# Row placement for the expert scatter: index production moved from GpSimd to VectorE

A Trainium2 kernel in raw Bass, reviewed for correctness before it was run.

## The reference

~~~python
import numpy as np
import jax
import jax.numpy as jnp
def _softmax(x, axis=-1):
    return jax.nn.softmax(x, axis=axis)
def _gelu(x):
    return jax.nn.gelu(x, approximate=True)
def _silu(x):
    return jax.nn.silu(x)
def _sigmoid(x):
    return jax.nn.sigmoid(x)
def _layernorm(x, axis=-1, eps=1e-05):
    m = jnp.mean(x, axis=axis, keepdims=True)
    v = jnp.var(x, axis=axis, keepdims=True)
    return (x - m) / jnp.sqrt(v + eps)
def _scatter_add(tgt, idx, src, axis=0):
    return tgt.at[idx].add(src)
def _segment_sum(src, seg, n):
    return jax.ops.segment_sum(src, seg, n)
kernel_name = 'mk_macaron_d1_jaxref_r8_043eac'
def setup_inputs(seed: int=0):
    np.random.seed(seed)
    _w = jnp.asarray
    def _L0_attn_setup():
        import jax, jax.numpy as jnp
        import numpy as np
        from jax import lax
        N_EMBD = 128
        N_HEAD = 16
        HEAD_DIM = N_EMBD // N_HEAD
        EPS = 1e-06
        B, T = (4, 256)
        def _feature_map(x):
            return jax.nn.elu(x) + 1.0
        key = jax.random.key(seed)
        ks = jax.random.split(key, 5)
        scale = 1.0 / np.sqrt(N_EMBD)
        return {'x': jax.random.normal(ks[0], (B, T, N_EMBD), jnp.float32), 'W_attn': jax.random.normal(ks[1], (N_EMBD, 3 * N_EMBD), jnp.float32) * scale, 'b_attn': jax.random.normal(ks[2], (3 * N_EMBD,), jnp.float32) * 0.01, 'W_proj': jax.random.normal(ks[3], (N_EMBD, N_EMBD), jnp.float32) * scale, 'b_proj': jax.random.normal(ks[4], (N_EMBD,), jnp.float32) * 0.01}
    _L0_attn_in = _L0_attn_setup()
    def _L0_ffn_setup():
        import jax, jax.numpy as jnp
        import numpy as np
        B, S = (4, 64)
        H = 128
        I = 352
        E = 8
        K = 2
        IS = 176
        key = jax.random.key(seed)
        ks = jax.random.split(key, 8)
        def init(k, shape, fan_in):
            return (jax.random.normal(k, shape, jnp.float32) / np.sqrt(fan_in)).astype(jnp.float32)
        return {'hidden_states': jax.random.normal(ks[0], (B, S, H), jnp.float32), 'gate_w': init(ks[1], (H, E), H), 'Wg': init(ks[2], (E, H, I), H), 'Wu': init(ks[3], (E, H, I), H), 'Wd': init(ks[4], (E, I, H), I), 'Sg': init(ks[5], (H, IS), H), 'Su': init(ks[6], (H, IS), H), 'Sd': init(ks[7], (IS, H), IS)}
    _L0_ffn_in = _L0_ffn_setup()
    _d = {'L0_attn_x': _L0_attn_in['x'], 'L0_attn_W_attn': _L0_attn_in['W_attn'], 'L0_attn_b_attn': _L0_attn_in['b_attn'], 'L0_attn_W_proj': _L0_attn_in['W_proj'], 'L0_attn_b_proj': _L0_attn_in['b_proj'], 'L0_ffn_gate_w': _L0_ffn_in['gate_w'], 'L0_ffn_Wg': _L0_ffn_in['Wg'], 'L0_ffn_Wu': _L0_ffn_in['Wu'], 'L0_ffn_Wd': _L0_ffn_in['Wd'], 'L0_ffn_Sg': _L0_ffn_in['Sg'], 'L0_ffn_Su': _L0_ffn_in['Su'], 'L0_ffn_Sd': _L0_ffn_in['Sd']}
    _x0 = _d['L0_attn_x']
    _d['L0_attn_x'] = jax.random.normal(jax.random.fold_in(jax.random.key(seed), 1), (32, 256, 128), dtype=_x0.dtype)
    del _x0
    return _d
def reference(L0_attn_x, L0_attn_W_attn, L0_attn_b_attn, L0_attn_W_proj, L0_attn_b_proj, L0_ffn_gate_w, L0_ffn_Wg, L0_ffn_Wu, L0_ffn_Wd, L0_ffn_Sg, L0_ffn_Su, L0_ffn_Sd):
    def _L0_attn_ref(x, W_attn, b_attn, W_proj, b_proj):
        import jax, jax.numpy as jnp
        import numpy as np
        from jax import lax
        N_EMBD = 128
        N_HEAD = 16
        HEAD_DIM = N_EMBD // N_HEAD
        EPS = 1e-06
        B, T = (4, 256)
        def _feature_map(x):
            return jax.nn.elu(x) + 1.0
        Bb, Tt, C = x.shape
        qkv = x @ W_attn + b_attn
        q, k, v = jnp.split(qkv, 3, axis=-1)
        def to_heads(t):
            return t.reshape(Bb, Tt, N_HEAD, HEAD_DIM).transpose(1, 0, 2, 3)
        q = _feature_map(to_heads(q))
        k = _feature_map(to_heads(k))
        v = to_heads(v)
        def step(carry, inp):
            kv, ksum = carry
            qt, kt, vt = inp
            kv = kv + kt[..., :, None] * vt[..., None, :]
            ksum = ksum + kt
            num = jnp.einsum('bhi,bhij->bhj', qt, kv)
            den = jnp.einsum('bhi,bhi->bh', qt, ksum)[..., None] + EPS
            return ((kv, ksum), num / den)
        init = (jnp.zeros((Bb, N_HEAD, HEAD_DIM, HEAD_DIM), x.dtype), jnp.zeros((Bb, N_HEAD, HEAD_DIM), x.dtype))
        _, y = lax.scan(step, init, (q, k, v))
        y = y.transpose(1, 0, 2, 3).reshape(Bb, Tt, C)
        return y @ W_proj + b_proj
    def _L0_ffn_ref(hidden_states, gate_w, Wg, Wu, Wd, Sg, Su, Sd):
        import jax, jax.numpy as jnp
        import numpy as np
        B, S = (4, 64)
        H = 128
        I = 352
        E = 8
        K = 2
        IS = 176
        b, s, h = hidden_states.shape
        x = hidden_states.reshape(-1, h)
        T = x.shape[0]
        logits = x @ gate_w
        top_v, top_i = jax.lax.top_k(logits, K)
        top_p = jax.nn.softmax(top_v, axis=-1)
        combine = jnp.zeros((T, E), x.dtype).at[jnp.arange(T)[:, None], top_i].add(top_p)
        g = jnp.einsum('th,ehi->tei', x, Wg)
        u = jnp.einsum('th,ehi->tei', x, Wu)
        d = jnp.einsum('tei,eih->teh', jax.nn.silu(g) * u, Wd)
        expert_out = jnp.einsum('te,teh->th', combine, d)
        shared = jax.nn.silu(x @ Sg) * (x @ Su) @ Sd
        return (expert_out + shared).reshape(b, s, h)
    x = L0_attn_x
    x = x + 0.5 * _L0_ffn_ref(_layernorm(x, axis=-1), L0_ffn_gate_w, L0_ffn_Wg, L0_ffn_Wu, L0_ffn_Wd, L0_ffn_Sg, L0_ffn_Su, L0_ffn_Sd)
    x = x + _L0_attn_ref(_layernorm(x, axis=-1), L0_attn_W_attn, L0_attn_b_attn, L0_attn_W_proj, L0_attn_b_proj)
    x = x + 0.5 * _L0_ffn_ref(_layernorm(x, axis=-1), L0_ffn_gate_w, L0_ffn_Wg, L0_ffn_Wu, L0_ffn_Wd, L0_ffn_Sg, L0_ffn_Su, L0_ffn_Sd)
    return x
_drawn_inputs = setup_inputs
def setup_inputs(seed=0):
    import zlib
    import numpy as np
    out = dict(_drawn_inputs(seed))
    spreads = {}
    factors = {'L0_attn_b_attn': 3.526, 'L0_attn_b_proj': 3.795}
    for name, (base, spread) in spreads.items():
        noise = np.random.default_rng([zlib.crc32(name.encode()), seed]).standard_normal(out[name].shape)
        drawn = base * np.exp(spread * noise) if base else spread * noise
        out[name] = jnp.asarray(drawn.astype(out[name].dtype))
    for name, factor in factors.items():
        out[name] = (out[name] * factor).astype(out[name].dtype)
    return out
~~~

## The kernel before

This version passed the check below.

Parts that the change does not touch are left out, as marked.

~~~python
from contextlib import ExitStack
import concourse.bass as bass
from concourse import mybir
F32, F16, I32, U32 = mybir.dt.float32, mybir.dt.float16, mybir.dt.int32, mybir.dt.uint32
ALU = mybir.AluOpType
ACT = mybir.ActivationFunctionType
AX = mybir.AxisListType
P = 128
D = 128
E = 8
K = 2
FI = 352
FS = 176
B, S = 32, 256
T = B * S
TILE = P
NJ = 4
GT = NJ * TILE
NG = T // GT
HEADS, HD = 16, 8
BLK = 256
HALVES = BLK // P
NBLK = T * K // BLK + E
NC = 3
FP = NC * P
SC = 2
UNITS = SC * 2
SW = FS // SC
REGION = T + BLK
ROWS = E * REGION + E * BLK
WORDS = 130
NOTOK = float(1 << 20)
SX, SWT, SH, SY, SBIAS = 10, 8, 2, 4, 10
EPS_LN, EPS_DEN = 1e-5, 1e-6
VD = HD + 1
KVW = HEADS * HD * VD
PHASES = 5
LAST = 4
def macaron(nc, x, w_attn, b_attn, w_proj, b_proj, gate_w, wg, wu, wd, sg, su, sd, out):
    ctx = ExitStack()
    with ctx:
        def sb(name, shape, dt=F32):
            return ctx.enter_context(nc.sbuf_tensor(name, shape, dt))
        def ps(name, shape, dt=F32):
            return ctx.enter_context(nc.psum_tensor(name, shape, dt))
        def sem(name):
            return ctx.enter_context(nc.semaphore(name))
        routed = nc.dram_tensor("routed_rows", (ROWS, WORDS), F32).ap()
        result = nc.dram_tensor("expert_results", (K * T, D), F32).ap()
        X = sb("X", [P, T // P * D])
        PR = sb("PR", [P, NG * NJ * K])
        WG = sb("WG", [P, 2, E * FP], F16)
        WU = sb("WU", [P, 2, E * FP], F16)
        WD = sb("WD", [P, 2, E * NC * D], F16)
        GW = sb("GW", [P, 2, E], F16)
        SGW = sb("SGW", [P, 2, FS], F16)
        SUW = sb("SUW", [P, 2, FS], F16)
        SDW = sb("SDW", [P, 2, SC * D], F16)
        AW = sb("AW", [P, 2, 3 * D], F16)
        PW = sb("PW", [P, 2, D], F16)
        WSIZE = E * NC * D
        space = sb("space", [P, 3 * WSIZE])
        expert_w = [space[:, w * WSIZE:(w + 1) * WSIZE] for w in range(3)]
        taken = [0]
        def reused(pattern, **sizes):
            n, at = 1, taken[0]
            for size in sizes.values():
                n *= size
            taken[0] += n
            return space[:, at:at + n].rearrange(pattern, **sizes)
        small_w = sb("small_w", [P, 2 * FS + SC * D + 4 * D + E])
        bias_f = sb("bias_f", [P, 4 * D])
        bias_l = sb("bias_l", [P, 4 * D], F16)
        bias = sb("bias", [P, 4 * D], F16)
        rows_a = sb("rows_a", [P, P], F16)
        rows_p = sb("rows_p", [P, P], F16)
        ident = sb("ident", [P, P], F16)
        before = sb("before", [P, P], F16)
        ones16 = sb("ones16", [P, P], F16)
        upto = sb("upto", [P, P])
        ones32 = sb("ones32", [P, P])
        expert_no = sb("expert_no", [P, NJ, E])
        block_no = sb("block_no", [P, NBLK])
        base = sb("base", [P, E])
        base_i = sb("base_i", [P, E], I32)
        region0 = sb("region0", [P, E])
        pad_rows = sb("pad_rows", [P, HALVES, WORDS])
        xn = sb("xn", [P, 2, NJ, D])
        stats = sb("stats", [P, 2, NJ, 6])
        mv = sb("mv", [P, 2, NJ, 2])
        var = sb("var", [P, 2, NJ])
        rstd = sb("rstd", [P, 2, NJ])
        shift = sb("shift", [P, 2, NJ])
        newton = sb("newton", [P, 2, NJ])
        row = [sb(f"row{u}", [P, NJ, WORDS]) for u in range(2)]
        xT = [sb(f"xT{u}", [P, 2, GT], F16) for u in range(2)]
        lg = sb("lg", [P, NJ, E])
        top = sb("top", [P, NJ, E])
        which = sb("which", [P, NJ, E], U32)
        margin = sb("margin", [P, NJ])
        pick = sb("pick", [P, K, NJ, E])
        chosen = sb("chosen", [P, NJ, E], F16)
        posb = sb("posb", [P, NJ, E])
        pk = sb("pk", [P, K, NJ, E])
        th = sb("th", [P, NJ])
        dstf = [sb(f"dstf{u}", [P, K, NJ]) for u in range(2)]
        dstc = sb("dstc", [P, K, NJ])
        idx = [sb(f"idx{u}", [P, K, NJ], U32) for u in range(2)]
        ssil = sb("ssil", [SW, SC, GT])
        sh32 = sb("sh32", [SW, SC, GT])
        shT = sb("shT", [SW, 2, SC, GT], F16)
        nb = sb("nb", [P, E])
        nbi = sb("nbi", [P, E], I32)
        cum = sb("cum", [P, E])
        past = sb("past", [P, NBLK, E])
        eb = sb("eb", [P, NBLK])
        startb = sb("startb", [P, NBLK])
        rowf = sb("rowf", [P, NBLK])
        row_i = sb("row_i", [P, NBLK], I32)
        exp_i = sb("exp_i", [P, NBLK], I32)
        xe = [sb(f"xe{u}", [P, HALVES, WORDS]) for u in range(2)]
        eT = [sb(f"eT{u}", [P, 2, BLK], F16) for u in range(2)]
        esil = [sb(f"esil{u}", [P, NC * BLK]) for u in range(2)]
        eh32 = [sb(f"eh32{u}", [P, NC * BLK]) for u in range(2)]
        ehT = [sb(f"ehT{u}", [P, 2, NC, BLK], F16) for u in range(2)]
        ey = [sb(f"ey{u}", [P, HALVES, D]) for u in range(2)]
        second = sb("second", [P, 2, HALVES])
        places = sb("places", [P, NBLK * HALVES])
        eidx = [sb(f"eidx{u}", [P, HALVES], U32) for u in range(2)]
        carrier = sb("carrier", [P, 2])
        Y = [reused("p (k j d) -> p k j d", k=K, j=NJ, d=D) for u in range(2)]
        YL = [space[:, u * K * GT:(u + 1) * K * GT].rearrange("p (k j d) -> p k j d", k=K, j=NJ) for u in range(LAST)]
        xa = sb("xa", [P, 2, NJ, D], F16)
        xaT = sb("xaT", [P, 2, GT], F16)
        relu = reused("p (q a d) -> p q a d", q=2, a=2, d=2 * D)
        expo = sb("expo", [P, 2, 2, 2 * D])
        qk = sb("qk", [P, 2, 2, 2 * D])
        val = sb("val", [P, 2, 2, HEADS, VD])
        kv = reused("p (q a w) -> p q a w", q=2, a=2, w=KVW)
        prod = sb("prod", [P, 2, KVW])
        num = reused("p (j h v) -> p j h v", j=NJ, h=HEADS, v=VD)
        rden = sb("rden", [P, NJ, HEADS])
        y32 = reused("p (j d) -> p j d", j=NJ, d=D)
        ya = sb("ya", [P, 2, NJ, D], F16)
        yaT = sb("yaT", [P, 2, GT], F16)
        is_row = sb("is_row", [P, 2])
        ffn = [0]
        PSUM = ps("PSUM", [P, 8 * 512])
        def bank(n, m=1):
            return PSUM[:, 512 * n:512 * (n + m)]
        PT = bank(0).bitcast(F16)
        PL = bank(1)
        PG = [bank(2), bank(3)]
        PO = bank(4)
        KV0 = (3 * 512 - KVW) // 2
        PKV = bank(5, 3)[:, KV0:KV0 + KVW]
        PE_T = bank(7).bitcast(F16)
        PE_Y = bank(6)
        s_small_weights, s_first_tokens, s_tokens = sem("s_small_weights"), sem("s_first_tokens"), sem("s_tokens")
        s_filled, s_constants, s_weights_low, s_weights_high = sem("s_filled"), sem("s_constants"), sem("s_weights_low"), sem("s_weights_high")
        s_expert_weights, s_bias_zeroed = [sem(f"s_expert_weights{w}") for w in range(3)], sem("s_bias_zeroed")
        s_phase = sem("s_phase")
        s_norm_high, s_norm_low, s_norm_turned, s_xT = sem("s_norm_high"), sem("s_norm_low"), sem("s_norm_turned"), sem("s_xT")
        s_logits, s_chosen, s_positions, s_placed_rows = sem("s_logits"), sem("s_chosen"), sem("s_positions"), sem("s_placed_rows")
        s_margin, s_tanh = sem("s_margin"), sem("s_tanh")
        s_shared_products, s_shared_silu, s_shared_hidden, s_shared_high, s_shared_low, s_shared_out, s_shared_added = (
            sem("s_shared_products"), sem("s_shared_silu"), sem("s_shared_hidden"), sem("s_shared_high"), sem("s_shared_low"), sem("s_shared_out"), sem("s_shared_added"))
        s_scattered = [sem("s_scattered0"), sem("s_scattered1")]
        s_row_ends, s_padded = sem("s_row_ends"), sem("s_padded")
        s_block_rows = [sem("s_block_rows0"), sem("s_block_rows1")]
        s_block_turned, s_block_T, s_block_products, s_block_silu, s_block_hidden, s_block_high, s_block_low, s_block_out, s_block_results, s_block_places = (
            sem("s_block_turned"), sem("s_block_T"), sem("s_block_products"), sem("s_block_silu"), sem("s_block_hidden"), sem("s_block_high"), sem("s_block_low"),
            sem("s_block_out"), sem("s_block_results"), sem("s_block_places"))
        s_carrier = sem("s_carrier")
        s_results = [sem("s_results0"), sem("s_results1")]
        s_Y = [sem("s_Y0"), sem("s_Y1")]
        s_YL = [sem(f"s_YL{u}") for u in range(LAST)]
        s_combined, s_weighed, s_deviations = sem("s_combined"), sem("s_weighed"), sem("s_deviations")
        s_attn_high, s_attn_low, s_attn_turned, s_xaT = sem("s_attn_high"), sem("s_attn_low"), sem("s_attn_turned"), sem("s_xaT")
        s_qkv_products, s_qkv_parts, s_features, s_outer, s_running_sums, s_sums_read = (
            sem("s_qkv_products"), sem("s_qkv_parts"), sem("s_features"), sem("s_outer"), sem("s_running_sums"), sem("s_sums_read"))
        s_y, s_y_high, s_y_low, s_y_turned, s_yaT, s_projected, s_attention_added = (
            sem("s_y"), sem("s_y_high"), sem("s_y_low"), sem("s_y_turned"), sem("s_yaT"), sem("s_projected"), sem("s_attention_added"))
        s_stored = sem("s_stored")
        def wait(eng, s, v):
            if not isinstance(v, int) or v > 0:
                eng.wait_ge(s, v)
        def phase_end(eng, n):
            eng.drain().then_inc(s_phase, 1)
            eng.wait_ge(s_phase, PHASES * n)
        def pairs(eng, first, last, step, tail=2):
            step(first, 0)
# ... lines 193 to 268 left out
                for k in range(K):
                    sp.dma_start(YL[u][:, k, :, :], results(g, k)).then_inc(s_YL[u], 16)
            sp.wait_ge(s_filled, 1)
            for e in range(E):
                sp.dma_start(routed[E * REGION + e * BLK:E * REGION + (e + 1) * BLK, :].rearrange("(h p) w -> p h w", p=P),
                             pad_rows[:, :, :]).then_inc(s_padded, 16)
            for f in range(2):
                pads(f)
                phase_end(sp, 2 * f + 1)
                pairs(sp, f * NBLK, (f + 1) * NBLK, load_block(f))
                phase_end(sp, 2 * f + 2)
                if f == 0:
                    pairs(sp, 0, NG, load_results)
            def store(g):
                sp.wait_ge(s_combined, g + (NG + 1))
                sp.dma_start(out[bass.ds(g * GT, GT), :].rearrange("(j p) d -> p j d", p=P), X3(g)).then_inc(s_stored, 16)
            for u in range(LAST):
                load_last(u, u)
            with sp.Fori(0, NG // LAST - 1) as i:
                for u in range(LAST):
                    store(i * LAST + u)
                    load_last(i * LAST + (LAST + u), u)
            for u in range(LAST):
                store(NG - LAST + u)
            sp.wait_ge(s_stored, 16 * NG)
        @block.gpsimd
        def _(pool):
            pool.memset(bias_f[:, :], 0.0)
            pool.drain().then_inc(s_bias_zeroed, 1)
            pool.memset(ones16[:, :], 1.0)
            pool.memset(rows_a[:, :], 0.0)
            pool.memset(rows_p[:, :], 0.0)
            pool.memset(ones32[:, :], 1.0)
            pool.memset(ident[:, :], 0.0)
            pool.memset(is_row[:, :], 0.0)
            pool.memset(pad_rows[:, :, :], 0.0)
            pool.drain()
            pool.memset(pad_rows[:, :, WORDS - 2:WORDS - 1], NOTOK)
            pool.memset(rows_a[0:2, :], 2.0 ** (SX + SWT - SBIAS))
            pool.memset(rows_p[0:2, :], 2.0 ** (SY + SWT - SBIAS))
            pool.drain().then_inc(s_filled, 1)
            pool.affine_select(out=ident[:, :], in_=ident[:, :], compare_op=ALU.not_equal, fill=1.0, base=0,
                               pattern=[[-1, P]], channel_multiplier=1)
            pool.affine_select(out=before[:, :], in_=ones16[:, :], compare_op=ALU.is_gt, fill=0.0, base=0,
                               pattern=[[1, P]], channel_multiplier=-1)
            pool.affine_select(out=upto[:, :], in_=ones32[:, :], compare_op=ALU.is_ge, fill=0.0, base=0,
                               pattern=[[1, P]], channel_multiplier=-1)
            pool.affine_select(out=is_row[:, :], in_=is_row[:, :], compare_op=ALU.not_equal, fill=1.0, base=0,
                               pattern=[[-1, 2]], channel_multiplier=1)
            pool.iota(expert_no[:, :, :], [[0, NJ], [1, E]], base=0, channel_multiplier=0,
                      allow_small_or_imprecise_dtypes=True)
            pool.iota(block_no[:, :], [[1, NBLK]], base=0, channel_multiplier=0,
                      allow_small_or_imprecise_dtypes=True)
            pool.iota(region0[:, :], [[REGION, E]], base=0, channel_multiplier=0,
                      allow_small_or_imprecise_dtypes=True)
            for u in range(2):
                pool.iota(row[u][:, :, WORDS - 2], [[TILE, NJ]], base=u * GT, channel_multiplier=1,
                          allow_small_or_imprecise_dtypes=True)
            pool.drain().then_inc(s_constants, 1)
            def scatter(n, u):
                pool.wait_ge(s_placed_rows, n + 1)
                pool.tensor_tensor(dstc[:, :, :], dstf[u][:, :, :],
                                   ones32[:, 0:K * NJ].rearrange("p (k j) -> p k j", k=K), ALU.mult)
                pool.drain()
                pool.tensor_copy(idx[u][:, :, :], dstc[:, :, :])
                pool.drain()
                for k in range(K):
                    for j in range(NJ):
                        pool.indirect_dma_start(routed, bass.IndirectOffsetOnAxis(ap=idx[u][:, k, j:j + 1], axis=0),
                                                row[u][:, j, :], None).then_inc(s_scattered[u], 16)
            def results(n, u):
                pool.wait_ge(s_block_results, n + 1)
                pool.tensor_tensor(carrier[:, u:u + 1], ones32[:, 0:1], ones32[:, 0:1], ALU.mult).then_inc(s_carrier, 1)
                for h in range(HALVES):
                    pool.indirect_dma_start(result, bass.IndirectOffsetOnAxis(ap=eidx[u][:, h:h + 1], axis=0),
                                            ey[u][:, h, :], None, bounds_check=K * T - 1, oob_is_err=False
                                            ).then_inc(s_results[u], 16)
            def low(n, dst, slot, high, s_high, s_low):
                pool.wait_ge(s_high, n + 1)
                pool.tensor_tensor(dst, xn[:, slot, :, :], high, ALU.subtract).then_inc(s_low, 1)
            def outer(m, q, a):
                pool.wait_ge(s_features, m * 2 + (q + 1))
                k4 = qk[:, q, a, D:2 * D].rearrange("p (h i j) -> p h i j", h=HEADS, j=1).to_broadcast([P, HEADS, HD, VD])
                v4 = val[:, q, a, :, :].rearrange("p h (i j) -> p h i j", i=1).to_broadcast([P, HEADS, HD, VD])
                pool.tensor_tensor(kv[:, q, a, :].rearrange("p (h i j) -> p h i j", h=HEADS, i=HD), k4, v4, ALU.mult
                                   ).then_inc(s_outer, 1)
            def combine(g, u):
                pool.wait_ge(s_weighed, g - 1)
                for k in range(K):
                    pool.tensor_tensor(X3(g), X3(g), Y[u][:, k, :, :], ALU.add)
                    last = pool.drain()
                last.then_inc(s_combined, 1)
            def row_low(n, u):
                low(n, row[u][:, :, D // 2:D].bitcast(F16), slot(n, u), row[u][:, :, 0:D // 2].bitcast(F16), s_norm_high, s_norm_low)
            for f in range(2):
                ffn[0] = f
                if f == 0:
                    pairs(pool, 0, NG, scatter)
                else:
                    def step(m, u, route, attend, ready, settle):
                        if attend:
                            outer(m + 1, 1, 0)
                        if ready and not (isinstance(m, int) and m in (-2, NG - 3)):
                            combine(m + 3, 1 - u)
                        if route:
                            row_low(m + NG, u)
                        if attend:
                            outer(m + 1, 1, 1)
                        if ready:
                            low(m + 2, xa[:, 1, :, :], 1, xa[:, 0, :, :], s_attn_high, s_attn_low)
                        if settle:
                            scatter(m + (NG - 1), 1 - u)
                        if ready:
                            outer(m + 2, 0, 0)
                            outer(m + 2, 0, 1)
                    for q in range(2):
                        pool.memset(val[:, q, :, :, HD:VD], 1.0)
                    streams_of(pool, step)
                for u in range(2):
                    pool.wait_ge(s_scattered[u], 16 * K * NJ * NG // 2 * (f + 1))
                phase_end(pool, 2 * f + 1)
                pairs(pool, f * NBLK, (f + 1) * NBLK, results)
                for u in range(2):
                    pool.wait_ge(s_results[u], 16 * HALVES * NBLK // 2 * (f + 1))
                phase_end(pool, 2 * f + 2)
        @block.scalar
        def _(act):
            def part(dst, src):
                act.activation(dst, src, ACT.Copy, scale=float(2 ** SWT))
            def expert_weights(n):
                act.wait_ge(s_expert_weights[n], 16 if n < 2 else 16 * NC)
                if n < 2:
                    W = (WG, WU)[n]
# ... lines 402 to 575 left out
        def _(pe):
# ... lines 577 to 649 left out
            def running_sums(m, q, a):
# ... lines 651 to 653 left out
                for lo, hi in ((0, 512 - KV0), (512 - KV0, 1024 - KV0), (1024 - KV0, KVW)):
                    mm = pe.matmul(PKV[:, lo:hi], upto[:, :], kv[:, q, a, lo:hi], start=True, stop=(a == 0))
                    if a:
                        mm = pe.matmul(PKV[:, lo:hi], ones32[:, :], kv[:, q, 0, lo:hi], start=False, stop=True)
                mm.then_inc(s_running_sums, 1)
            def y_transposes(m, ready):
# ... lines 660 to 743 left out
            def streams(m, u, route, attend, ready, settle):
# ... lines 745 to 759 left out
                if route:
                    transposes(n, u, m)
                    if settle:
                        pe.wait_ge(s_placed_rows, n)
                    logits(n, u)
                if ready:
# ... lines 766 to 802 left out
        def _(dve):
            def low(dst, src, high, scale):
                return dve.scalar_tensor_tensor(out=dst, in0=src, scalar=float(2 ** scale), in1=high,
                                                op0=ALU.mult, op1=ALU.subtract)
            def e3(ap, n):
                return ap.rearrange("p (e i) -> p e i", e=E)[:, :, 0:n]
# ... lines 809 to 813 left out
            def expert_weights(n):
                dve.wait_ge(s_weights_high, n + 2)
                if n < 2:
                    W = (WG, WU)[n]
                    low(e3(W[:, 1, :], FI), expert_w[n][:, 0:E * FI].rearrange("p (e i) -> p e i", e=E), e3(W[:, 0, :], FI), SWT)
                else:
                    v, h, l = (a.rearrange("p (e c h) -> p e c h", e=E, c=NC) for a in (expert_w[2][:, :], WD[:, 0, :], WD[:, 1, :]))
                    low(l[:, :, 0:NC - 1, :], v[:, :, 0:NC - 1, :], h[:, :, 0:NC - 1, :], SWT)
                    q = FI - 2 * P
                    low(l[0:q, :, NC - 1, :], v[0:q, :, NC - 1, :], h[0:q, :, NC - 1, :], SWT)
            def moments(slot, g):
                xs = X3(g)
                for j in range(NJ):
                    dve.bn_stats(stats[:, slot, j, :], xs[:, j, :])
                dve.drain()
                for j in range(NJ):
                    dve.bn_aggr(mv[:, slot, j, :], stats[:, slot, j, :])
            def deviations(count):
                v, y, a = var[:, :, :], rstd[:, :, :], newton[:, :, :]
                dve.drain()
                dve.tensor_scalar(v, mv[:, :, :, 1], EPS_LN, 2.0 ** (-2 * SX), ALU.add, ALU.mult)
                dve.drain()
                dve.tensor_single_scalar(a.bitcast(I32), v.bitcast(I32), 1, ALU.arith_shift_right)
                dve.drain()
                dve.tensor_scalar(y.bitcast(I32), a.bitcast(I32), -1.0, float(0x5f3759df), ALU.mult, ALU.add)
                dve.drain()
                for _ in range(3):
                    dve.tensor_tensor(a, y, y, ALU.mult)
                    dve.drain()
                    dve.scalar_tensor_tensor(out=a, in0=a, scalar=-0.5, in1=v, op0=ALU.mult, op1=ALU.mult)
                    dve.drain()
                    dve.scalar_tensor_tensor(out=y, in0=a, scalar=1.5, in1=y, op0=ALU.add, op1=ALU.mult)
                    dve.drain()
                dve.scalar_tensor_tensor(out=shift[:, :, :], in0=mv[:, :, :, 0], scalar=-1.0, in1=y, op0=ALU.mult,
                                         op1=ALU.mult).then_inc(s_deviations, count)
            def choose(n, u, g):
                dve.wait_ge(s_logits, n + 1)
                dve.tensor_copy(lg[:, :, :], PL[:, 0:NJ * E].rearrange("p (j e) -> p j e", j=NJ))
                dve.drain()
                for j in range(NJ):
                    dve.max(top[:, j, :], lg[:, j, :])
                dve.drain()
                for j in range(NJ):
                    dve.max_index(which[:, j, :], top[:, j, :], lg[:, j, :])
                dve.tensor_tensor(margin[:, :], top[:, :, 0], top[:, :, 1], ALU.subtract).then_inc(s_margin, 1)
                dve.drain()
                dve.tensor_tensor(pick[:, :, :, :],
                                  expert_no[:, :, :].rearrange("p (k j) e -> p k j e", k=1).to_broadcast([P, K, NJ, E]),
                                  which[:, :, 0:K].rearrange("p j (k e) -> p k j e", e=1).to_broadcast([P, K, NJ, E]),
                                  ALU.is_equal)
                dve.tensor_copy(row[u][:, :, WORDS - 1], which[:, :, 0])
                if not isinstance(n, int) or n >= 2:
                    dve.tensor_scalar(row[u][:, :, WORDS - 2], row[u][:, :, WORDS - 2], float(2 * GT), None, ALU.add)
                dve.drain()
                dve.tensor_tensor(chosen[:, :, :], pick[:, 0, :, :], pick[:, 1, :, :], ALU.add).then_inc(s_chosen, 1)
            def place(n, u, g):
                dve.wait_ge(s_positions, n + 1)
                pos = PL[:, 64:64 + (NJ + 1) * E].rearrange("p (j e) -> p j e", j=NJ + 1)
                bj = base[:, :].rearrange("p (j e) -> p j e", j=1).to_broadcast([P, NJ, E])
                dve.tensor_tensor(posb[:, :, :], pos[:, 0:NJ, :], bj, ALU.add)
                dve.drain()
                dve.tensor_tensor(base[:, :], base[:, :], pos[:, NJ, :], ALU.add)
                pb = posb[:, :, :].rearrange("p (k j) e -> p k j e", k=1).to_broadcast([P, K, NJ, E])
                dve.tensor_tensor(pk[:, :, :, :], pick[:, :, :, :], pb, ALU.mult)
                dve.drain()
                dve.tensor_reduce(dstf[u][:, :, :], pk[:, :, :, :], AX.X, ALU.add).then_inc(s_placed_rows, 1)
            def probabilities(n, g):
                dve.wait_ge(s_tanh, n + 1)
                pr = PR[:, cols(g, NJ * K)].rearrange("p (j k) -> p j k", k=K)
                for k in range(K):
                    dve.tensor_scalar(pr[:, :, k], th[:, :], 0.5 - k, 0.5, ALU.mult, ALU.add)
            def shared(n, c, h):
                dve.wait_ge(s_shared_silu, n * UNITS + (c * 2 + h + 1))
                t = slice(h * GT // 2, (h + 1) * GT // 2)
                dve.scalar_tensor_tensor(out=sh32[:, c, t], in0=PG[h][0:SW, GT // 2:GT], scalar=2.0 ** (SH - SX - SWT),
                                         in1=ssil[:, c, t], op0=ALU.mult, op1=ALU.mult).then_inc(s_shared_hidden, 1)
            def shared_low(n):
                dve.wait_ge(s_shared_high, n + 1)
                low(shT[:, 1, :, :], sh32[:, :, :], shT[:, 0, :, :], 0).then_inc(s_shared_low, 1)
            def shared_add(n, g):
                dve.wait_ge(s_shared_out, n + 1)
                xg = X[:, cols(g, GT)]
                dve.scalar_tensor_tensor(out=xg, in0=PO[:, :], scalar=0.5 * 2.0 ** -(SH + SWT), in1=xg,
                                         op0=ALU.mult, op1=ALU.add).then_inc(s_shared_added, 1)
            def ends():
                dve.drain()
                dve.tensor_copy(base_i[:, :], base[:, :]).then_inc(s_row_ends, 1)
            def tables():
                dve.tensor_tensor(nb[:, :], base[:, :], region0[:, :], ALU.subtract)
                dve.drain()
                dve.tensor_scalar(nb[:, :], nb[:, :], float(BLK - 1), None, ALU.add)
                dve.drain()
                dve.tensor_copy(nbi[:, :], nb[:, :])
                dve.drain()
                dve.tensor_single_scalar(nbi[:, :], nbi[:, :], BLK.bit_length() - 1, ALU.arith_shift_right)
                dve.drain()
                dve.tensor_copy(nb[:, :], nbi[:, :])
                dve.drain()
                dve.tensor_copy(cum[:, 0:1], nb[:, 0:1])
                for e in range(1, E):
                    dve.drain()
                    dve.tensor_tensor(cum[:, e:e + 1], cum[:, e - 1:e], nb[:, e:e + 1], ALU.add)
                dve.drain()
                dve.tensor_tensor(past[:, :, :], block_no[:, :].rearrange("p (b e) -> p b e", e=1).to_broadcast([P, NBLK, E]),
                                  cum[:, :].rearrange("p (b e) -> p b e", b=1).to_broadcast([P, NBLK, E]), ALU.is_ge)
                dve.drain()
                dve.tensor_reduce(eb[:, :], past[:, :, :], AX.X, ALU.add)
                dve.drain()
                dve.tensor_tensor(past[:, :, :], past[:, :, :],
                                  nb[:, :].rearrange("p (b e) -> p b e", b=1).to_broadcast([P, NBLK, E]), ALU.mult)
                dve.drain()
                dve.tensor_reduce(startb[:, :], past[:, :, :], AX.X, ALU.add)
                dve.drain()
                dve.tensor_tensor(rowf[:, :], block_no[:, :], startb[:, :], ALU.subtract)
                dve.drain()
                dve.tensor_scalar(startb[:, :], eb[:, :], float(REGION), None, ALU.mult)
                dve.drain()
                dve.scalar_tensor_tensor(out=rowf[:, :], in0=rowf[:, :], scalar=float(BLK), in1=startb[:, :],
                                         op0=ALU.mult, op1=ALU.add)
                dve.tensor_scalar(eb[:, :], eb[:, :], float(E - 1), None, ALU.min)
                dve.drain()
                dve.tensor_copy(row_i[:, :], rowf[:, :])
                dve.tensor_copy(exp_i[:, :], eb[:, :])
                dve.tensor_copy(base[:, :], region0[:, :])
            def block_mult(n, u):
                dve.wait_ge(s_block_silu, n + 1)
                at = 1536 * u + NC * BLK
                dve.scalar_tensor_tensor(out=eh32[u][:, :], in0=PSUM[:, at:at + NC * BLK], scalar=2.0 ** (SH - SX - SWT),
                                         in1=esil[u][:, :], op0=ALU.mult, op1=ALU.mult).then_inc(s_block_hidden, 1)
            def block_in(n, u, m):
                dve.wait_ge(s_block_turned, n + 1)
                dve.tensor_copy(eT[u][:, :, :], PE_T[:, 0:2 * BLK].rearrange("p (a t) -> p a t", a=2)).then_inc(s_block_T, 1)
                dve.tensor_scalar(second[:, u, :], xe[u][:, :, WORDS - 1], eb[:, bass.ds(m, 1)], float(T),
                                  ALU.not_equal, ALU.mult)
                dve.drain()
                dve.tensor_tensor(places[:, cols(m, HALVES)], second[:, u, :], xe[u][:, :, WORDS - 2], ALU.add).then_inc(s_block_places, 1)
            def block_low(n, u):
                dve.wait_ge(s_block_high, n + 1)
# ... lines 952 to 972 left out
            def combine_first(g):
                dve.wait_ge(s_Y[g], 16 * K)
                xs = X3(g)
                for k in range(K):
                    for j in range(NJ):
                        dve.scalar_tensor_tensor(out=xs[:, j, :], in0=Y[g][:, k, j, :],
                                                 scalar=PR[:, cols(g, NJ * K, j * K + k, 1)], in1=xs[:, j, :],
                                                 op0=ALU.mult, op1=ALU.add)
                    last = dve.drain()
                last.then_inc(s_combined, 1)
            def combine_last(g, u):
                dve.wait_ge(s_YL[u], (g - u) * (16 * K // LAST) + 16 * K)
                xs = X3(g)
                for j in range(NJ):
                    dve.scalar_tensor_tensor(out=xs[:, j, :], in0=YL[u][:, 0, j, :], scalar=PR[:, cols(g, NJ * K, j * K, 1)],
                                             in1=xs[:, j, :], op0=ALU.mult, op1=ALU.add)
                dve.drain()
                dve.wait_ge(s_weighed, g + (NG - 1))
                dve.tensor_tensor(xs, xs, YL[u][:, 1, :, :], ALU.add).then_inc(s_combined, 1)
            def features(m, q):
                dve.wait_ge(s_qkv_parts, m * NJ + (2 * q + 2))
                dve.scalar_tensor_tensor(out=qk[:, q, :, :], in0=expo[:, q, :, :], scalar=1.0, in1=relu[:, q, :, :],
                                         op0=ALU.min, op1=ALU.add).then_inc(s_features, 1)
            def attend(m, q, a):
                j = 2 * q + a
                dve.wait_ge(s_running_sums, m * NJ + (j + 1))
                q4 = qk[:, q, a, 0:D].rearrange("p (h i j) -> p h i j", h=HEADS, j=1).to_broadcast([P, HEADS, HD, VD])
                dve.tensor_tensor(prod[:, a, :].rearrange("p (h i j) -> p h i j", h=HEADS, i=HD),
                                  PKV[:, :].rearrange("p (h i j) -> p h i j", h=HEADS, i=HD), q4, ALU.mult).then_inc(s_sums_read, 1)
                dve.drain()
                dve.tensor_reduce(num[:, j, :, :], prod[:, a, :].rearrange("p (h i j) -> p h j i", h=HEADS, i=HD),
                                  AX.X, ALU.add)
            def divide(m):
                dve.drain()
                dve.tensor_scalar(rden[:, :, :], num[:, :, :, HD], EPS_DEN, None, ALU.add)
                dve.drain()
                dve.reciprocal(rden[:, :, :], rden[:, :, :])
                dve.drain()
                dve.tensor_tensor(y32[:, :, :].rearrange("p j (h i) -> p j h i", h=HEADS), num[:, :, :, 0:HD],
                                  rden[:, :, :].rearrange("p j (h i) -> p j h i", i=1).to_broadcast([P, NJ, HEADS, HD]),
                                  ALU.mult).then_inc(s_y, 1)
            def y_low(m):
                dve.wait_ge(s_y_high, m + 1)
                low(ya[:, 1, :, :], y32[:, :, :], ya[:, 0, :, :], SY).then_inc(s_y_low, 1)
            def attention_add(m):
                dve.wait_ge(s_projected, m + 1)
                xg = X[:, cols(m, GT)]
                dve.scalar_tensor_tensor(out=xg, in0=PO[:, :], scalar=2.0 ** -(SY + SWT), in1=xg, op0=ALU.mult,
                                         op1=ALU.add).then_inc(s_attention_added, 1)
                dve.drain()
            dve.wait_ge(s_first_tokens, 32)
# ... lines 1024 to 1070 left out
            dve.drain()
            dve.tensor_scalar(bias_l[:, :], bias_l[:, :], is_row[:, 1:2], None, ALU.mult)
            dve.drain()
            dve.scalar_tensor_tensor(out=bias[:, :], in0=bias[:, :], scalar=is_row[:, 0:1], in1=bias_l[:, :],
                                     op0=ALU.mult, op1=ALU.add)
            dve.drain().then_inc(s_weights_low, 1)
            dve.tensor_copy(base[:, :], region0[:, :])
# ... lines 1078 to 1133 left out
            for u in range(2):
                dve.tensor_scalar(row[u][:, :, WORDS - 2], row[u][:, :, WORDS - 2], float(-T), None, ALU.add)
            combine_first(0)
            moments(1, 0)
# ... lines 1138 to 1144 left out
_INS = ['L0_attn_x', 'L0_attn_W_attn', 'L0_attn_b_attn', 'L0_attn_W_proj', 'L0_attn_b_proj', 'L0_ffn_gate_w',
        'L0_ffn_Wg', 'L0_ffn_Wu', 'L0_ffn_Wd', 'L0_ffn_Sg', 'L0_ffn_Su', 'L0_ffn_Sd']
def kernel(**inputs):
# ... lines 1148 to 1153 left out
    for name in _INS:
# ... lines 1155 to 1158 left out
        args.append(nc.dram_tensor(f"in_{name}_dram", a.shape, _mybir.dt.from_np(a.dtype), kind="ExternalInput").ap())
    args.append(nc.dram_tensor("out_0_dram", (T, D), _mybir.dt.float32, kind="ExternalOutput").ap())
# ... lines 1161 to 1164 left out
~~~

## The change

The destination row of every routed token is now produced directly as an unsigned integer by VectorE, so GpSimd no longer copies and converts it before each group of scatters. Each row has at most one nonzero candidate among its eight experts, so a maximum replaces the sum and can write the U32 `idx` tile. GpSimd keeps one tiny multiply after its wait, in the manner of `carrier` in `results`. This drops two GpSimd ops, two drains and the tiles `dstf` and `dstc` from every group.

~~~diff
--- before.py
+++ after.py
@@ -102,10 +102,8 @@
         chosen = sb("chosen", [P, NJ, E], F16)
         posb = sb("posb", [P, NJ, E])
         pk = sb("pk", [P, K, NJ, E])
         th = sb("th", [P, NJ])
-        dstf = [sb(f"dstf{u}", [P, K, NJ]) for u in range(2)]
-        dstc = sb("dstc", [P, K, NJ])
         idx = [sb(f"idx{u}", [P, K, NJ], U32) for u in range(2)]
         ssil = sb("ssil", [SW, SC, GT])
         sh32 = sb("sh32", [SW, SC, GT])
         shT = sb("shT", [SW, 2, SC, GT], F16)
@@ -127,8 +125,9 @@
         second = sb("second", [P, 2, HALVES])
         places = sb("places", [P, NBLK * HALVES])
         eidx = [sb(f"eidx{u}", [P, HALVES], U32) for u in range(2)]
         carrier = sb("carrier", [P, 2])
+        ticket = sb("ticket", [P, 2])
         Y = [reused("p (k j d) -> p k j d", k=K, j=NJ, d=D) for u in range(2)]
         YL = [space[:, u * K * GT:(u + 1) * K * GT].rearrange("p (k j d) -> p k j d", k=K, j=NJ) for u in range(LAST)]
         xa = sb("xa", [P, 2, NJ, D], F16)
         xaT = sb("xaT", [P, 2, GT], F16)
@@ -326,13 +325,9 @@
                           allow_small_or_imprecise_dtypes=True)
             pool.drain().then_inc(s_constants, 1)
             def scatter(n, u):
                 pool.wait_ge(s_placed_rows, n + 1)
-                pool.tensor_tensor(dstc[:, :, :], dstf[u][:, :, :],
-                                   ones32[:, 0:K * NJ].rearrange("p (k j) -> p k j", k=K), ALU.mult)
-                pool.drain()
-                pool.tensor_copy(idx[u][:, :, :], dstc[:, :, :])
-                pool.drain()
+                pool.tensor_tensor(ticket[:, u:u + 1], ones32[:, 0:1], ones32[:, 0:1], ALU.mult)
                 for k in range(K):
                     for j in range(NJ):
                         pool.indirect_dma_start(routed, bass.IndirectOffsetOnAxis(ap=idx[u][:, k, j:j + 1], axis=0),
                                                 row[u][:, j, :], None).then_inc(s_scattered[u], 16)
@@ -875,9 +870,9 @@
                 dve.tensor_tensor(base[:, :], base[:, :], pos[:, NJ, :], ALU.add)
                 pb = posb[:, :, :].rearrange("p (k j) e -> p k j e", k=1).to_broadcast([P, K, NJ, E])
                 dve.tensor_tensor(pk[:, :, :, :], pick[:, :, :, :], pb, ALU.mult)
                 dve.drain()
-                dve.tensor_reduce(dstf[u][:, :, :], pk[:, :, :, :], AX.X, ALU.add).then_inc(s_placed_rows, 1)
+                dve.tensor_reduce(idx[u][:, :, :], pk[:, :, :, :], AX.X, ALU.max).then_inc(s_placed_rows, 1)
             def probabilities(n, g):
                 dve.wait_ge(s_tanh, n + 1)
                 pr = PR[:, cols(g, NJ * K)].rearrange("p (j k) -> p j k", k=K)
                 for k in range(K):
~~~

## The check

The check is the build for the chip, then a run in the instruction-level simulator with its race detector on. The run must end, and the outputs must be finite and agree with the reference within bounds. The ways it can end:

A. it passes
B. a data race: two accesses to the same memory (SBUF, PSUM or DRAM) that nothing orders, a PSUM bank conflict among them
C. a semaphore race: a wait that different increments can meet, or an increment or clear that is not ordered with a wait and can change what the wait sees
D. deadlock or hang: instructions wait on each other for ever, whether the build finds the cycle, the simulator stops, or the run times out
E. NaN or inf turns up in an output or on the way
F. wrong values: finite, but they differ from the reference by more than the check allows
G. a read of memory that was never written or still holds another tile's data, or an access out of bounds
H. the build refuses the kernel: no space, an operand or instruction that the hardware rules do not allow, or a check of the builder such as low-precision accumulation
I. the chip stops the program with an error

## The review, before the run

**Values and dtypes.** `pk` is `pick * posb`, with one expert picked per (k, j). Positions and `base` are nonnegative, so the max over E equals the former sum, and expert 0 at position 0 still gives 0. The largest row index is below 8 × (8192 + 256) = 67584, far under 2^24, so the fp32 value is an exact integer and converts exactly to U32. The output shape `[P, K, NJ]` is unchanged. Using max instead of add also avoids a low-precision accumulation check on an integer output.

**`idx[u]`, write to read.** `tensor_reduce(idx[u]...)` carries `.then_inc(s_placed_rows, 1)`, one per group. GpSimd waits `n + 1`, so the DMAs see the finished tile. `results` already uses the same sequence of wait, small multiply, then indirect DMA with no drain between them.

**`idx[u]`, reuse.** Group n+2 overwrites `idx[u]` on VectorE while group n's eight DMAs may still read it. The writer of `row[u]` must already wait for those eight DMAs (`s_scattered[u]`, 128 per group). `place(n+2)` follows it through norm, transposes, logits, `s_chosen` and `s_positions`. The wait itself is in omitted lines, but the old code needed it for `row[u]` too. Safe.

**`row[u]` read by the scatter.** In the second FFN, GpSimd's own `row_low` writes part of the row, and the removed drains used to stand before the DMA. `row_low` increments `s_norm_low`, and that reaches `s_placed_rows` through PE and VectorE. The last two words are written by VectorE before drains that precede the reduce. Safe.

**Counts.** `s_placed_rows` and `s_scattered` keep the same increments. The phase-end wait `16 * K * NJ * NG // 2 * (f + 1)` = 1024 per phase still matches 8 groups × 8 DMAs × 16. No new wait was added, so no new cycle can form.

**`ticket`.** This is the new tile, and it deserves the least trust. `pool.tensor_tensor(ticket[:, u:u + 1], ...)` has neither `.then_inc` nor a drain. In phase f = 0 GpSimd runs only `pairs(pool, 0, NG, scatter)`, with NG = 16. Column 0 is written for n = 0, 2, …, 14 and column 1 for n = 1, 3, …, 15. Two writes of one column are therefore two groups apart, with only waits and DMA issues between them, apart from the multiply on the other column.

The old body drained twice per group, which ordered every GpSimd write. Now nothing reports that the write of group 0 completed before group 2 writes the same bytes. `s_scattered` reports completion of the DMAs, which do not touch `ticket`. `s_placed_rows` reports VectorE. Neither carries the completion of the multiply. The Trainium skill's GPSIMD Engine Reference says consecutive Pool instructions are no barrier and that completion gates only what waits on the instruction's semaphore.

The rest of the kernel treats same-engine hazards strictly. The `pad_rows` memset is drained before the narrower memset over it, and `prod` and `second` alternate slots across drains. The closest model, `carrier[:, u:u + 1]`, has `.then_inc(s_carrier, 1)`. That semaphore's waiter is in omitted lines, but ordering the repeated carrier writes is its likeliest use. `ticket` copies the two columns without the semaphore.

In phase f = 1 the drains in `combine`, and semaphores raised by later GpSimd ops, cover most of the gap. The exposure is the first phase, from n = 2 on.

The data in `ticket` is never used and both writes store 1.0, so values cannot go wrong. Only a detector that demands order for same-engine write after write would object. It passes if that detector exempts such writes, or if it counts a DMA's completion as proof that earlier GpSimd work finished.

A 0.31, B 0.58, C 0.02, D 0.02, E 0.005, F 0.02, G 0.01, H 0.03, I 0.005.

Forecast: B

## The result

The version failed with a data race.

~~~text
RaceCondition: Single-core race (core 0)
WRITE(ticket) without proper synchronization with prior op WRITE(ticket) which is Pool instruction #26, but this WRITE is only synchronized with Pool instructions through #25.
Prior Instruction I-694 :  PL TensorTensor wait:S[s_placed_rows]>=1 out=[dt.float32@ticket_set:[[2, 128], [1, 1]]] in=[dt.float32@ones32_set:[[128, 128], [1, 1]], dt.float32@ones32_set:[[128, 128], [1, 1]]] op=AluOpType.mult 
Current Instruction I-755 :  PL TensorTensor wait:S[s_placed_rows]>=R[Pool_tmp_752] out=[dt.float32@ticket_set:[[2, 128], [1, 1]]] in=[dt.float32@ones32_set:[[128, 128], [1, 1]], dt.float32@ones32_set:[[128, 128], [1, 1]]] op=AluOpType.mult 
~~~

## The repair

A later version passed the same check. Against the failing version:

~~~diff
--- before.py
+++ after.py
@@ -165,18 +165,19 @@
         s_shared_products, s_shared_silu, s_shared_hidden, s_shared_high, s_shared_low, s_shared_out, s_shared_added = (
             sem("s_shared_products"), sem("s_shared_silu"), sem("s_shared_hidden"), sem("s_shared_high"), sem("s_shared_low"), sem("s_shared_out"), sem("s_shared_added"))
         s_scattered = [sem("s_scattered0"), sem("s_scattered1")]
         s_row_ends, s_padded = sem("s_row_ends"), sem("s_padded")
         s_block_rows = [sem("s_block_rows0"), sem("s_block_rows1")]
         s_block_turned, s_block_T, s_block_products, s_block_silu, s_block_hidden, s_block_high, s_block_low, s_block_out, s_block_results, s_block_places = (
             sem("s_block_turned"), sem("s_block_T"), sem("s_block_products"), sem("s_block_silu"), sem("s_block_hidden"), sem("s_block_high"), sem("s_block_low"),
             sem("s_block_out"), sem("s_block_results"), sem("s_block_places"))
         s_carrier = sem("s_carrier")
+        s_ticket = sem("s_ticket")
         s_results = [sem("s_results0"), sem("s_results1")]
         s_Y = [sem("s_Y0"), sem("s_Y1")]
         s_YL = [sem(f"s_YL{u}") for u in range(LAST)]
         s_combined, s_weighed, s_deviations = sem("s_combined"), sem("s_weighed"), sem("s_deviations")
         s_attn_high, s_attn_low, s_attn_turned, s_xaT = sem("s_attn_high"), sem("s_attn_low"), sem("s_attn_turned"), sem("s_xaT")
         s_qkv_products, s_qkv_parts, s_features, s_outer, s_running_sums, s_sums_read = (
             sem("s_qkv_products"), sem("s_qkv_parts"), sem("s_features"), sem("s_outer"), sem("s_running_sums"), sem("s_sums_read"))
         s_y, s_y_high, s_y_low, s_y_turned, s_yaT, s_projected, s_attention_added = (
             sem("s_y"), sem("s_y_high"), sem("s_y_low"), sem("s_y_turned"), sem("s_yaT"), sem("s_projected"), sem("s_attention_added"))
@@ -320,19 +321,19 @@
                       allow_small_or_imprecise_dtypes=True)
             pool.iota(region0[:, :], [[REGION, E]], base=0, channel_multiplier=0,
                       allow_small_or_imprecise_dtypes=True)
             for u in range(2):
                 pool.iota(row[u][:, :, WORDS - 2], [[TILE, NJ]], base=u * GT, channel_multiplier=1,
                           allow_small_or_imprecise_dtypes=True)
             pool.drain().then_inc(s_constants, 1)
             def scatter(n, u):
                 pool.wait_ge(s_placed_rows, n + 1)
-                pool.tensor_tensor(ticket[:, u:u + 1], ones32[:, 0:1], ones32[:, 0:1], ALU.mult)
+                pool.tensor_tensor(ticket[:, u:u + 1], ones32[:, 0:1], ones32[:, 0:1], ALU.mult).then_inc(s_ticket, 1)
                 for k in range(K):
                     for j in range(NJ):
                         pool.indirect_dma_start(routed, bass.IndirectOffsetOnAxis(ap=idx[u][:, k, j:j + 1], axis=0),
                                                 row[u][:, j, :], None).then_inc(s_scattered[u], 16)
             def results(n, u):
                 pool.wait_ge(s_block_results, n + 1)
                 pool.tensor_tensor(carrier[:, u:u + 1], ones32[:, 0:1], ones32[:, 0:1], ALU.mult).then_inc(s_carrier, 1)
                 for h in range(HALVES):
                     pool.indirect_dma_start(result, bass.IndirectOffsetOnAxis(ap=eidx[u][:, h:h + 1], axis=0),
@@ -865,18 +866,19 @@
                 dve.wait_ge(s_positions, n + 1)
                 pos = PL[:, 64:64 + (NJ + 1) * E].rearrange("p (j e) -> p j e", j=NJ + 1)
                 bj = base[:, :].rearrange("p (j e) -> p j e", j=1).to_broadcast([P, NJ, E])
                 dve.tensor_tensor(posb[:, :, :], pos[:, 0:NJ, :], bj, ALU.add)
                 dve.drain()
                 dve.tensor_tensor(base[:, :], base[:, :], pos[:, NJ, :], ALU.add)
                 pb = posb[:, :, :].rearrange("p (k j) e -> p k j e", k=1).to_broadcast([P, K, NJ, E])
                 dve.tensor_tensor(pk[:, :, :, :], pick[:, :, :, :], pb, ALU.mult)
                 dve.drain()
+                wait(dve, s_ticket, n - 1)
                 dve.tensor_reduce(idx[u][:, :, :], pk[:, :, :, :], AX.X, ALU.max).then_inc(s_placed_rows, 1)
             def probabilities(n, g):
                 dve.wait_ge(s_tanh, n + 1)
                 pr = PR[:, cols(g, NJ * K)].rearrange("p (j k) -> p j k", k=K)
                 for k in range(K):
                     dve.tensor_scalar(pr[:, :, k], th[:, :], 0.5 - k, 0.5, ALU.mult, ALU.add)
             def shared(n, c, h):
                 dve.wait_ge(s_shared_silu, n * UNITS + (c * 2 + h + 1))
                 t = slice(h * GT // 2, (h + 1) * GT // 2)
~~~

## Which parts matter

Each of these was run through the same check:

- only the part of the repair at lines 174 to 174 (from `s_results = [sem("s_results0"), sem("s_results1")]`) of the failing version: failed with a data race, as before
- the repair without its part at lines 329 to 329 (from `pool.tensor_tensor(ticket[:, u:u + 1], ones32[:, 0:1], ones32[:, 0:1],`) of the failing version: deadlocked ("DeadlockException: Deadlock detected! / simulate(): machine quiescent with 20 timeline(s) still parked — deadlock: /   core 0 I-103: parked on SemWait { wait: SyncWait { sync_type: semaphore, id: 131, ant_name: Some("s_row_ends"), wait_mode: sem_ge_imm, wait_value: Some(1), wait_reg: None }, receive_overhead_ns: 0 }")
- the repair without its part at lines 874 to 874 (from `dve.tensor_reduce(idx[u][:, :, :], pk[:, :, :, :], AX.X, ALU.max).then`) of the failing version: failed with a data race, as before

## Why

**The fault.** The cause is the line the change puts into `scatter`:

`pool.tensor_tensor(ticket[:, u:u + 1], ones32[:, 0:1], ones32[:, 0:1], ALU.mult)`

It raises no semaphore, and the change also removes the two `pool.drain()` calls that stood in every call of `scatter`. `ticket` has two columns, chosen by `u`, so calls n and n + 2 write the same bytes.

**The message.** `scatter(n, u)` begins with `pool.wait_ge(s_placed_rows, n + 1)`. The prior instruction I-694 carries `wait:S[s_placed_rows]>=1`, so it is n = 0, column 0. The current instruction I-755 takes its wait value from a register, so it lies in a loop and its trip is not printed. The next call that can write column 0 is n = 2.

Before I-755, Pool has waited for VectorE's placement of that later group. That wait shows that VectorE ran far enough. It does not show that Pool's own multiply has completed, because nothing VectorE waits for is raised by the multiply. The DMAs issued after it raise `s_scattered[u]`, which reports the DMAs. So the checker knows Pool to be complete only through #25, while the earlier write is #26.

**The repair.** The multiply gains `.then_inc(s_ticket, 1)`, and `place` gains `wait(dve, s_ticket, n - 1)` just before the reduce that raises `s_placed_rows`. The chain is then:

1. The multiply of group n - 2 completes and brings `s_ticket` to n - 1.
2. VectorE passes its wait in `place(n)`.
3. The reduce raises `s_placed_rows` to n + 1.
4. Pool passes its wait in `scatter(n)` and writes the same column again.

For n = 0 and n = 1 the value n - 1 is not positive, and the helper `wait` skips it. For n = 2 the value is 1, which the write of n = 0 supplies.

**What the partial runs decide.**
- The declaration of `s_ticket` alone leaves the race.
- Without the wait in `place` the race stays, so an increment that nobody waits for orders nothing.
- Without the increment the run deadlocks. `place(2)` waits for `s_ticket` to reach 1, and nothing raises it. The instruction the tool prints is parked on `s_row_ends`, which is raised in `ends()` on VectorE. `ends()` copies the final `base`, so it should come after the last `place`, though the calls are in omitted lines. VectorE is then stuck before it, and the waiter for `s_row_ends` is a consequence of that.

The increment and the wait cure the race together, and the declaration only gives them a name. The order they set up is real, although both writes store 1.0.

The unsigned output, `ALU.max` and the removal of `dstf` and `dstc` are unchanged in the passing version, so they are not the fault.

**Not settled.** A `pool.drain()` after the multiply was not run. Leaving the multiply out altogether was not run either, so the evidence does not show whether the DMAs need it after the wait. The message does not say which Pool instruction #25 is.

## On a chip

Most likely only the checker objects. By the code both writes store 1.0 and nothing reads `ticket`, which is named only on lines this change adds; by the Trainium skill's "GPSIMD Engine Reference" each core serves its own partitions and starts the next instruction after finishing its share of the last, so both writes to a given partition come from the same core. No run on a chip is shown.

## The review in hindsight

The forecast was right, and the step that decided it was this one: "Two writes of one column are therefore two groups apart, with only waits and DMA issues between them." The multiply on the other column also stands between them, and it raises no semaphore either. The review then asked of each semaphore in that stretch whose completion it reports, and found that "Neither carries the completion of the multiply." The tool names such a pair of writes, with n = 0 as the earlier one; the trip of the later one is not printed.

The comparison with `carrier`, which has `.then_inc(s_carrier, 1)`, pointed at half of the repair. The run without the wait in `place` shows that the increment alone would not have been enough. The review allowed for this by naming the waiter of `s_carrier` as lying in omitted lines.

One step could have been sharper. The skill's warning on consecutive Pool instructions concerns a read of partitions that a different core wrote. Here both writes go to the same partitions, so the page supports the general point on completion but not harm on a chip. The review did limit the harm to a detector's objection.

## What to carry to other kernels

When a change removes a drain, list every read and write on that engine which the drain also ordered, and every new write that takes its place, scratch tiles with unused contents included. For each slot that two compute ops of one engine other than TensorE use, find an explicit drain between the two accesses, or a signal raised by the earlier instruction itself or by a later compute op of its engine, and a wait for that signal that lies on the path to the later one. A semaphore raised by another engine that had not itself waited for the earlier write, or by a DMA issued afterwards, did not count here as completion of that write. An increment without a waiter left the race, and a wait without an increment deadlocked, so add the two together.
